# A change to a kernel

A Trainium2 kernel in Tile. Each change is traced through the code before it is run; then its result is given, and at the end why.

## The reference

~~~python
import numpy as np
import jax
import jax.numpy as jnp
def _softmax(x, axis=-1):
    return jax.nn.softmax(x, axis=axis)
def _gelu(x):
    return jax.nn.gelu(x, approximate=True)
def _silu(x):
    return jax.nn.silu(x)
def _sigmoid(x):
    return jax.nn.sigmoid(x)
def _layernorm(x, axis=-1, eps=1e-05):
    m = jnp.mean(x, axis=axis, keepdims=True)
    v = jnp.var(x, axis=axis, keepdims=True)
    return (x - m) / jnp.sqrt(v + eps)
def _scatter_add(tgt, idx, src, axis=0):
    return tgt.at[idx].add(src)
def _segment_sum(src, seg, n):
    return jax.ops.segment_sum(src, seg, n)
kernel_name = 'mk_gnn_preln_d1_gnn_r8_98e71b'
def setup_inputs(seed: int=0):
    np.random.seed(seed)
    _w = jnp.asarray
    def _rec_inputs():
        import jax
        import jax.numpy as jnp
        _gk = jax.random.key(seed)
        x = -0.0005121 + 1.001 * jax.random.normal(jax.random.fold_in(_gk, 1), (12500, 64), jnp.float32)
        _s = jax.random.randint(jax.random.fold_in(_gk, 2), (100000,), 0, 12500, jnp.int32)
        _d = jax.random.randint(jax.random.fold_in(_gk, 3), (100000,), 0, 12500, jnp.int32)
        _loop = jnp.arange(12500, dtype=jnp.int32)
        src = jnp.concatenate([_s, _d, _loop])
        dst = jnp.concatenate([_d, _s, _loop])
        _o = jnp.argsort(dst, stable=True)
        src = src[_o]
        dst = dst[_o]
        edge_weight1 = jax.random.uniform(jax.random.fold_in(_gk, 12), (212500, 1), jnp.float32, 0.0, 0.999999)
        return (x, src, dst, edge_weight1)
    x, src, dst, edge_weight1 = _rec_inputs()
    def _L0_gnn_setup():
        import jax, jax.numpy as jnp
        import numpy as np
        N_NODES = 6250
        N_EDGES = 100000
        NODE_NF = 64
        HIDDEN_NF = 128
        def _linear_params(key, fan_in, fan_out):
            kw, kb = jax.random.split(key)
            bound = 1.0 / np.sqrt(fan_in)
            W = jax.random.uniform(kw, (fan_in, fan_out), minval=-bound, maxval=bound, dtype=jnp.float32)
            b = jax.random.uniform(kb, (fan_out,), minval=-bound, maxval=bound, dtype=jnp.float32)
            return (W, b)
        key = jax.random.key(seed)
        ks = jax.random.split(key, 8)
        h = jax.random.normal(ks[0], (N_NODES, NODE_NF), dtype=jnp.float32)
        row = jax.random.randint(ks[1], (N_EDGES,), 0, N_NODES)
        col = jax.random.randint(ks[2], (N_EDGES,), 0, N_NODES)
        dist = jax.random.uniform(ks[3], (N_EDGES, 1), dtype=jnp.float32)
        eW1, eb1 = _linear_params(ks[4], 2 * NODE_NF + 1, HIDDEN_NF)
        eW2, eb2 = _linear_params(ks[5], HIDDEN_NF, HIDDEN_NF)
        nW1, nb1 = _linear_params(ks[6], HIDDEN_NF + NODE_NF, HIDDEN_NF)
        nW2, nb2 = _linear_params(ks[7], HIDDEN_NF, NODE_NF)
        return {'h': h, 'row': row, 'col': col, 'dist': dist, 'eW1': eW1, 'eb1': eb1, 'eW2': eW2, 'eb2': eb2, 'nW1': nW1, 'nb1': nb1, 'nW2': nW2, 'nb2': nb2}
    _L0_gnn_all = _L0_gnn_setup()
    _L0_gnn_in = {k: v for k, v in _L0_gnn_all.items() if k in ('eW1', 'eb1', 'eW2', 'eb2', 'nW1', 'nb1', 'nW2', 'nb2')}
    del _L0_gnn_all
    return {'x': x, 'src': src, 'dst': dst, 'edge_weight1': edge_weight1, 'L0_gnn_eW1': _L0_gnn_in['eW1'], 'L0_gnn_eb1': _L0_gnn_in['eb1'], 'L0_gnn_eW2': _L0_gnn_in['eW2'], 'L0_gnn_eb2': _L0_gnn_in['eb2'], 'L0_gnn_nW1': _L0_gnn_in['nW1'], 'L0_gnn_nb1': _L0_gnn_in['nb1'], 'L0_gnn_nW2': _L0_gnn_in['nW2'], 'L0_gnn_nb2': _L0_gnn_in['nb2']}
def reference(x, src, dst, edge_weight1, L0_gnn_eW1, L0_gnn_eb1, L0_gnn_eW2, L0_gnn_eb2, L0_gnn_nW1, L0_gnn_nb1, L0_gnn_nW2, L0_gnn_nb2):
    import jax
    import jax.numpy as jnp
    def _L0_gnn_ref(h, row, col, dist, eW1, eb1, eW2, eb2, nW1, nb1, nW2, nb2):
        import jax, jax.numpy as jnp
        import numpy as np
        N_NODES = 6250
        N_EDGES = 100000
        NODE_NF = 64
        HIDDEN_NF = 128
        def _linear_params(key, fan_in, fan_out):
            kw, kb = jax.random.split(key)
            bound = 1.0 / np.sqrt(fan_in)
            W = jax.random.uniform(kw, (fan_in, fan_out), minval=-bound, maxval=bound, dtype=jnp.float32)
            b = jax.random.uniform(kb, (fan_out,), minval=-bound, maxval=bound, dtype=jnp.float32)
            return (W, b)
        edge_in = jnp.concatenate([h[row], h[col], dist], axis=1)
        e = jax.nn.silu(edge_in @ eW1 + eb1)
        e = jax.nn.silu(e @ eW2 + eb2)
        agg = jax.ops.segment_sum(e, row, num_segments=h.shape[0])
        node_in = jnp.concatenate([h, agg], axis=1)
        out = jax.nn.silu(node_in @ nW1 + nb1) @ nW2 + nb2
        return out
    h = jnp.maximum(_layernorm(x, axis=-1), 0.0)
    x = x + _L0_gnn_ref(h, src, dst, edge_weight1, L0_gnn_eW1, L0_gnn_eb1, L0_gnn_eW2, L0_gnn_eb2, L0_gnn_nW1, L0_gnn_nb1, L0_gnn_nW2, L0_gnn_nb2)
    return x
_drawn_inputs = setup_inputs
def setup_inputs(seed=0):
    import zlib
    import numpy as np
    out = dict(_drawn_inputs(seed))
    spreads = {}
    factors = {'edge_weight1': 43.543, 'L0_gnn_eb1': 2.706, 'L0_gnn_nb1': 4.602}
    for name, (base, spread) in spreads.items():
        noise = np.random.default_rng([zlib.crc32(name.encode()), seed]).standard_normal(out[name].shape)
        drawn = base * np.exp(spread * noise) if base else spread * noise
        out[name] = jnp.asarray(drawn.astype(out[name].dtype))
    for name, factor in factors.items():
        out[name] = (out[name] * factor).astype(out[name].dtype)
    return out
~~~

## The kernel

This version passes the check below. Parts that the changes do not touch are left out, as marked.

~~~python
import itertools
from contextlib import ExitStack
import concourse.bass as bass
import concourse.tile as tile
from concourse import mybir
from concourse._compat import with_exitstack
from concourse.masks import make_identity
F32 = mybir.dt.float32
F32R = mybir.dt.float32r
F16 = mybir.dt.float16
BF16 = mybir.dt.bfloat16
I32 = mybir.dt.int32
AF = mybir.ActivationFunctionType
OP = mybir.AluOpType
# ... lines 15 to 17 left out
P = 128
L = 125
WL = 60
STEP = 25
SPAN = 3 * STEP + WL
FEW = 12
HB = 64
BLK = 1024
HALF = BLK // 2
TB = BLK // P
PAIR = 2 * BLK
G = 4
W = 144
# ... lines 31 to 33 left out
ENDS = [P * sum(n for n, _, _ in LEVELS[: w + 1]) for w in range(len(LEVELS))]
SURE = [end - spare for end, (_, _, spare) in zip(ENDS, LEVELS)]
ROWS = ENDS[-1]
CAP = ROWS // P
FIRST = 4
ZP, ZB = 96, 5
# ... lines 40 to 43 left out
def rows_of(ap, parts):
    return bass.AP(tensor=ap.tensor, offset=ap.offset, ap=[[0, parts], [1, ap.shape[-1]]])
def halves(ap):
    return ap.bitcast(F32R)
@with_exitstack
def tile_gnn(ctx: ExitStack, tc: tile.TileContext, x, src, dst, ew, eW1, eb1, eW2, eb2, nW1, nb1, nW2, nb2, out):
    nc = tc.nc
    N, D = x.shape
    H = eW2.shape[0]
    E = src.shape[0]
    assert D == 64 and H == P and N % L == 0
    NB = N // L
    assert NB % G == 0 and NB <= P
    NP = -(-E // PAIR)
# ... lines 58 to 63 stand in the diff
    zeros = const.tile([ZP, P * G * W // ZP], F32, name="zeros")
    nc.gpsimd.memset(zeros, 0.0)
    quads = q[: NB * ROWS, :].rearrange("(b s) w -> b (s w)", s=G * ROWS)
    fills = [
        (w, B, r)
        for w, (_, _, spare) in enumerate(LEVELS)
# ... lines 70 to 74 left out
    def fill(w, B, r):
        part = quads[B : B + ZB, r * G * W : min(r + P, ENDS[w]) * G * W].rearrange("b (r n) -> r b n", r=ZP)
        i = nc.scalar.dma_start(part, zeros[:, None, : part.shape[-1]].to_broadcast(list(part.shape))).ins
        for group in ("rows", "loads"):
            tc.declare_no_dep(i, group=group, reason="rows of ranks that lie before the empty slots")
        tc.add_to_no_dep_group(f"fills{w}", i)
        filled[w].append(i.name)
    def rows16(dma, to, of):
# ... lines 83 to 89 stand in the diff
    fp1 = feeding.enter_context(tc.tile_pool(name="fp1", bufs=1, side="right"))
    lp = listing.enter_context(tc.tile_pool(name="lists", bufs=1, side="right"))
    xss = [fp1.tile([P, CH, D], F32, name=f"xs{i}") for i in range(3)]
    x0 = lp.tile([P, NE, D], F32, name="x0")
# ... lines 94 to 154 stand in the diff
    w1n = const.tile([P, H], F32, name="w1n")
# ... lines 156 to 161 stand in the diff
    nc.vector.tensor_scalar(plus, part, HB - 0.5, None, op0=OP.is_gt)
    nc.vector.scalar_tensor_tensor(same, plus, -float(HB), part, op0=OP.mult, op1=OP.add)
    row = const.tile([P, 2], F32, name="row")
    nc.vector.tensor_copy(row[:, 0:1], same)
    nc.vector.tensor_scalar(row[:, 1:2], plus, float(STEP), None, op0=OP.mult)
    nc.vector.tensor_scalar(plus, same, float(WL + 2), None, op0=OP.is_equal)
# ... lines 168 to 174 stand in the diff
    nc.vector.tensor_scalar(since, diff, 0.5, float(G), op0=OP.is_lt, op1=OP.mult)
    earlier = const.tile([P, TB, TB], BF16, name="earlier")
# ... lines 177 to 186 stand in the diff
    rowsD = const.tile([P, NT, 2, HALF], BF16, name="rowsD")
    tb0 = dram.tile([P * NE, 2 * H], F32, name="tb0")
    tb00 = dram.tile([P * G, 2 * H], F32, name="tb00")
    ta_buckets, tb_buckets = (t.rearrange("(l b) f -> l b f", b=NB) for t in (ta, tb))
    def product(s, hr, ps, tag, to):
        abs_ = []
        for a in range(2):
# ... lines 194 to 216 stand in the diff
            for g in range(2):
                nc.gpsimd.dma_start(win[at : at + 3, g, a], three2)
    for xs in xss:
        nc.gpsimd.memset(xs, 0.0)
    w2 = const.tile([P, H], F32, name="w2")
    w1g = const.tile([P, H], F32, name="w1g")
    w2n = const.tile([P, D], F32, name="w2n")
    nb1c = const.tile([P, 1], F32, name="nb1c")
    nb2b = const.tile([P, D], F32, name="nb2b")
# ... lines 226 to 232 left out
        nc.gpsimd.dma_start(nb1c, bass.AP(tensor=nb1.tensor, offset=nb1.offset, ap=[[1, P], [1, 1]]))
# ... lines 234 to 245 left out
    def nodes(B, xr, zo, ps, sb, tag, bank=None, then=()):
# ... lines 247 to 263 left out
        os_ = sb.tile([L, G, D], F32, name="os")
        nc.vector.tensor_tensor(os_, o, xr, op=OP.add)
        for more in then:
            nc.vector.tensor_copy(bank, more())
        yield
        rows16(nc.sync.dma_start, out_rows[:, b : b + G, :], os_)
    NQ, NA, NO = 4, 3, 5
    ld = ctx.enter_context(tc.tile_pool(name="ld", bufs=3))
    wk = ctx.enter_context(tc.tile_pool(name="wk", bufs=2))
# ... lines 273 to 287 stand in the diff
        nc.tensor.matmul(misc, before, none[:, 0:1].to_broadcast([P, G * P]), start=True, stop=True)
        nc.vector.tensor_scalar(numbers, nodes1[:, :NB], -1.0, None, op0=OP.add)
        nc.vector.tensor_copy(spots, nodes1)
        zone = const.tile([P, NB], F32, name="zone")
        nc.vector.tensor_scalar(zone, nodes1[:, :NB], -(0.5 + G / 2), 1.0 / G, op0=OP.add, op1=OP.mult)
# ... lines 293 to 312 stand in the diff
        def spread(s):
            if s < nblocks:
                p, g = s // 2, s % 2
# ... lines 316 to 322 stand in the diff
                table, end = (tb0, NE * P) if s < EARLY else (tb, NB * P)
                if s < 2 * FIRST_PAIRS:
                    table, end = tb00, G * P
                assert s < EARLY or len(done_b) == NB // G
                if g == 0:
                    of = identb[:, p % HB :: HB][:, :, None].to_broadcast([P, 2, HB])
                    nc.scalar.copy(sels[p % NW].rearrange("p (a m) -> p a m", a=2), of)
                    at = nc.sync.value_load(base_i[:, p : p + 1], min_val=0, max_val=end - SPAN)
                    for a in range(2):
                        rows = table[bass.ds(at, SPAN), :]
                        of = [[2 * H, WL], [4 * STEP * H, 2], [1, 2 * H]]
# ... lines 334 to 340 stand in the diff
            for _ in before_count.pop(s, ()):
                pass
            win, pick = blk[s]
            p, g = s // 2, s % 2
            def picked():
                bc = lists.pop(s)
                nc.vector.scalar_tensor_tensor(halves(pick), bc, same, extras[p % 2][:, g], op0=OP.is_equal, op1=OP.add)
            n = min(BLK, E - s * BLK)
            mine = bkt[:, g * TB : (g + 1) * TB, p]
# ... lines 350 to 354 left out
            for k, m, at in shape:
                if k * m:
                    nc.vector.tensor_tensor(
                        oh[:k, at : at + m],
                        numbers[:k, None, :].to_broadcast([k, m, NB]),
                        mine[:k, at : at + m, None].to_broadcast([k, m, NB]),
                        op=OP.is_equal,
                    )
            each = wk.tile([P, NB], BF16, name="each")
            with nc.allow_low_precision("whole numbers up to eight"):
                nc.vector.tensor_reduce(each, oh.rearrange("p t b -> p b t"), AX.X, OP.add)
            spread(s)
            yield
            if s:
# ... lines 369 to 376 stand in the diff
            nc.vector.tensor_tensor(
                alike, mine[:, :, None].to_broadcast(wide), mine[:, None, :].to_broadcast(wide), op=OP.is_equal
            )
            nc.vector.tensor_tensor(terms[:, :, NB:], alike, earlier, op=OP.mult)
            yield
            nc.vector.tensor_tensor(terms[:, :, :NB], oh, upto[:, None, :].to_broadcast([P, TB, NB]), op=OP.mult)
            rank = wk.tile([P, TB], F32, name="rank")
            nc.vector.tensor_reduce(rank, terms, AX.X, OP.add)
# ... lines 385 to 392 stand in the diff
            limits = [(SURE[w] + 0.1, OP.is_gt) for w in ready_at if s + 1 == ready_at[w]]
            closed = s + 1 == nblocks or needed[s + 1] != needed[s]
            if closed:
                limits.append((SURE[needed[s]] - 0.1, OP.is_lt))
            if s + 1 == nblocks:
                limits.append((ROWS + 0.1, OP.is_gt))
            for limit, op in limits:
                u = wk.tile([1, NB + 1], F32, name="u")
                nc.vector.tensor_tensor(u[:, :NB], upto[:1], zone[:1], op=OP.subtract)
# ... lines 402 to 414 left out
        def send(s):
            p, g = s // 2, s % 2
            win, pick = blk.pop(s)
# ... lines 418 to 420 left out
            to = ranked.pop(s)
            places = locE[:, g * TB : (g + 1) * TB, p].rearrange("p (a i t) -> p i t a", a=2, i=2)
            for i in range(2):
# ... lines 424 to 440 left out
                for ts, k in same:
                    at = places[:, i, ts, :k]
                    nc.scalar.copy(qs[:, ts, :k, H:], at[:, :, :, None].to_broadcast(list(at.shape) + [W - H]))
                for a in range(2):
                    for t in range(2 * i, 2 * i + 2):
# ... lines 446 to 460 left out
                            for zeroed in filled[w] if s >= ready_at[w] else []:
                                tc.add_manual_dep(ins, zeroed, AFTER)
                        tc.add_to_no_dep_group("rows", ins)
                        tc.add_to_no_dep_group(f"rows{needed[s]}", ins)
                        last_rows[s] = ins
                yield
        last_rows = {}
        def send_all(s0, s1):
            for s in range(s0, s1):
                load(s + 2)
# ... lines 471 to 477 stand in the diff
                    pending[needed[s]] -= j == PIECES - 1
                    yield
                if s + 1 == nblocks:
                    pending[needed[s]] -= 1
                    yield
        batches = [(w, B, n) for w, (n, _, _) in enumerate(LEVELS) for B in range(NB // G)]
        steps = [(w, B, n, g) for w, B, n in batches for g in range(n)]
        PIECES = 1 + TB // G
        pending = [needed.count(w) for w in range(len(LEVELS))]
# ... lines 487 to 489 left out
        def fetch(i):
# ... lines 491 to 494 left out
            at = B * G * ROWS + G * (ENDS[c] - n * P)
# ... lines 496 to 516 left out
        def of(k):
# ... lines 518 to 529 left out
        def s_pt(k):
# ... lines 531 to 537 left out
            for b, same in itertools.groupby(range(G), lambda t: tiles[t][1]):
                same = list(same)
                cols = slice(same[0], same[-1] + 1)
                for i in range(2):
                    nc.tensor.matmul(
# ... lines 543 to 547 left out
                        skip_group_check=True,
# ... lines 549 to 593 left out
        def s_add(k):
# ... lines 595 to 603 left out
            if c == len(LEVELS) - 1:
# ... lines 605 to 607 left out
                tails.append(nodes(B, *node_in[B], mm, ndp[1], "mm", bank, then))
        tails, node_in = [], {}
        turn = [
            (s_pt, 1), (s_add, -2), None, (s_bias, 1), (s_p2, 0), (s_one, 3), None, (s_turn, 2), (s_one_t, 2), None, (s_seg, -1), None,
        ]
        hooks = sum(1 for s in turn if s is None)
        def norm(xs, n):
            xs = xs[:, :n, :]
            wide = [P, n, D]
# ... lines 617 to 623 stand in the diff
            var = fp.tile([P, NE], F32, name="var")[:, :n]
            nc.vector.tensor_reduce(var, xs, AX.X, OP.add)
            nc.vector.tensor_scalar(var, var, 1.0 / D, EPS, op0=OP.mult, op1=OP.add)
            nc.scalar.activation(var, var, AF.Sqrt)
            yield
            nc.vector.reciprocal(var, var)
            nc.vector.scalar_tensor_tensor(xs, cen, 0.0, var[:, :, None].to_broadcast(wide), op0=OP.max, op1=OP.mult)
            yield
        def turned(xs, g):
            ht = mm.tile([P, G // 2, P], F32, name="ht", tag="mm")
            for i in range(G // 2):
                nc.tensor.transpose(
                    ht[:, i, :], xs[:, g + 2 * i : g + 2 * i + 2, :].rearrange("p j d -> p (j d)"), ident
                )
            hr = fp.tile([P, G // 2, P], F32, name="hr")
            nc.scalar.copy(hr, ht)
            return hr
        def first_rows(g):
# ... lines 642 to 648 stand in the diff
            for to in ([tb00.rearrange("(p j) f -> p j f", j=G)] if g == 0 else []) + [rows]:
                nc.sync.dma_start(to, got.rearrange("p g k h -> p g (k h)"))
            yield
        def loaded(b0, n, xs):
            for part_ in (slice(0, 112), slice(112, L)):
                nc.sync.dma_start(xs[part_, :n, :], x_rows[part_, b0 : b0 + n, :])
            yield
        def normed(b0, n, xs):
            yield from norm(xs, n)
            yield
            ready.add(b0)
        def products(b0, g, xs):
            assert b0 in ready
            b = b0 + g
# ... lines 663 to 669 stand in the diff
                half = slice(a * D, (a + 1) * D)
                nc.tensor.matmul(zo[a], w1n[half, :], hr[half, :, :L], start=True, stop=True)
            for a in range(2):
                nc.scalar.copy(zos.rearrange("p (i a l) -> p i a l", a=2, l=L)[:, :, a], zo[a])
            yield
            nc.sync.dma_start(own[:, b // G, :], zos)
# ... lines 676 to 682 stand in the diff
            yield
        def turns(todo, width):
            todo, doing = [x if type(x) is tuple else (None, x) for x in todo], []
            while todo or doing:
                if todo and len(doing) < width and (todo[0][0] is None or todo[0][0] in ready):
                    doing.append(todo.pop(0)[1])
                for d in list(doing):
                    if next(d, 0) == 0:
# ... lines 691 to 699 stand in the diff
            )
            nc.vector.tensor_scalar(
# ... lines 702 to 727 stand in the diff
            yield
            nc.vector.tensor_scalar(t[:, of], sf[:, of], 0.5 - NB / 2, 1.0 / NB, op0=OP.add, op1=OP.mult)
            nc.vector.tensor_scalar(t[:, of], t[:, of], float(3 * 2**22), None, op0=OP.add)
            nc.vector.tensor_scalar(t[:, of], t[:, of], -float(3 * 2**22), None, op0=OP.add)
# ... lines 732 to 749 stand in the diff
            fv, low = f.rearrange("p t g e -> p (t g) e"), lo.rearrange("p t g -> p (t g)")
            for i, (op, sign, limit) in enumerate(((OP.max, 1.0, WL - 0.5), (OP.min, -1.0, 0.5))):
                for j in range(2 * NT):
                    nc.vector.tensor_reduce(ends[:, i, j : j + 1], fv[:, j : j + 1, :], AX.X, op)
                    yield
                nc.vector.tensor_tensor(ends[:, i, :], ends[:, i, :], low, op=OP.subtract)
                nc.vector.tensor_scalar(ends[:, i, :], ends[:, i, :], sign, limit, op0=OP.mult, op1=OP.is_gt)
                yield
            nc.vector.tensor_reduce(bad[:, 0:1], ends.rearrange("p i g -> p (i g)"), AX.X, OP.max)
            yield
        def groups():
            starts = list(range(0, NB, CH))
            size = lambda b0: min(CH, NB - b0)
            of = [(b0, size(b0), xss[i % len(xss)]) for i, b0 in enumerate(starts)]
            todo = [loaded(*of[0]), loaded(*of[1]), normed(*of[0])]
            for i, b0 in enumerate(starts):
                if i + 2 < len(starts):
                    todo.append((b0, loaded(*of[i + 2])))
                todo += [(b0, products(b0, g, of[i][2])) for g in range(0, size(b0), G)]
                if i + 1 < len(starts):
                    todo.insert(len(todo) - size(b0) // G + 1, normed(*of[i + 1]))
            return todo
# ... lines 772 to 812 stand in the diff
        lda = work.enter_context(tc.tile_pool(name="lda", bufs=NA))
        ones_ = work.enter_context(tc.tile_pool(name="ones", bufs=NO))
        ndp = []
        pieces = send_all(2 * FIRST, nblocks)
        LEAD = 3 * PIECES
        total = PIECES * (nblocks - 2 * FIRST)
        goal_of = lambda w: min(PIECES * (LEVELS[w][1] - 2 * FIRST) + LEAD, total)
# ... lines 820 to 828 left out
        first = -3
# ... lines 830 to 838 left out
        at = 0
        ending = [(s_add, -2), (s_seg, -1), None, None, (s_add, -1), None, None]
        for k in range(first, len(steps) + 1):
            for s in turn if k < len(steps) else ending:
                if s is None:
                    w, _, n, g = steps[min(max(k, 0), len(steps) - 1)]
# ... lines 845 to 873 left out
    with tc.If(flag > 0):
        general_sums(tc, N, E, NB, H, src, dst, ew, ta, tb, aggT, eW1[2 * D : 2 * D + 1, :], eb1, w2, ident, ones, eb2r, part)
        with tc.tile_pool(name="fin", bufs=2) as fin, tc.tile_pool(name="fps", bufs=4, space=PSUM) as fps:
# ... lines 877 to 879 left out
def general_sums(tc, N, E, NB, H, src, dst, ew, ta, tb, aggT, w1d_row, eb1, w2, ident, ones, eb2r, part):
# ... lines 881 to 883 left out
    with ExitStack() as ctx:
        gd = ctx.enter_context(tc.tile_pool(name="gd", bufs=1, space=DRAM))
        gc = ctx.enter_context(tc.tile_pool(name="gc", bufs=1))
        gw = ctx.enter_context(tc.tile_pool(name="gw", bufs=1))
# ... lines 888 to 900 left out
        before = gc.tile([P, P], F32, name="before")
        nc.vector.tensor_scalar(before, diff, 0.0, None, op0=OP.is_lt)
        spare = gc.tile([P, 1], F32, name="spare")
        nc.vector.tensor_scalar(spare, part, float(N), None, op0=OP.add)
        def tile_of(at, n):
# ... lines 906 to 915 left out
            for k, (idx, table) in enumerate(((si, ta[:]), (di, tb[:]))):
                got = gw.tile([P, 2 * H], F32, name=f"got{k}")
# ... lines 918 to 925 left out
            sf = gw.tile([P, 1], F32, name="gsf")
# ... lines 927 to 935 left out
            to = gw.tile([P, 1], F32, name="gto")
# ... lines 937 to 951 left out
            add = gw.tile([P, H], F32, name="gadd")
# ... lines 953 to 994 left out
~~~

## The check

Each version is built for the chip and then run in the instruction-level simulator with its race detector on. The run must end, and the outputs must be finite and agree with the reference within bounds. A version can fail by a data race, a semaphore race, a deadlock, NaN or inf, wrong values, a read of memory that it has not written, or a refusal by the build. The simulator fills memory that was never written with NaN and refuses most reads of bytes that still belong to an earlier tile. Tile gives a tile its slot at its first write; tiles of one tag take their slots in the order in which the code first writes them, while other ready work may be reordered; a deadlock over slots is found when the kernel is built.

## Change 1, to the kernel above

~~~diff
--- before.py
+++ after.py
@@ -58,6 +58,12 @@
     LAST = E - (NP - 1) * PAIR
     PAD = PAIR - LAST
     assert LEVELS[-1][1] == -(-E // BLK) and PAD < BLK and PAD % FEW == 0 and (-PAD) % HALF >= FEW
+    work = ExitStack()
+    work.enter_context(
+        tc.manual_schedule(
+            engines={mybir.EngineType.PE, mybir.EngineType.DVE, mybir.EngineType.Activation, mybir.EngineType.SP}
+        )
+    )
     const = ctx.enter_context(tc.tile_pool(name="const", bufs=1))
     dram = ctx.enter_context(tc.tile_pool(name="dram", bufs=1, space=DRAM))
     q = dram.tile([(NB * CAP + 1) * P, W], F32, name="q")
@@ -83,7 +89,7 @@
         for part in (slice(0, 112), slice(112, L)):
             dma(to[part], of[part])
     CH = 12
-    NE, EARLY, FIRST_PAIRS = 16, 30, 2
+    NE, EARLY, FIRST_PAIRS = 16, 30, 3
     x_rows = x.rearrange("(l b) d -> l b d", b=NB)
     feeding, listing = ExitStack(), ExitStack()
     fp = feeding.enter_context(tc.tile_pool(name="fp", bufs=3, side="right"))
@@ -94,61 +100,16 @@
     srcR = lp.tile([NP, PAIR], I32, name="srcR")
     NT = -(-NP // HB)
     dstR = lp.tile([P, NT, 2, HALF], I32, name="dstR")
-    firstR = lp.tile([P, NT], I32, name="firstR")
     sf, t = (lp.tile([NP, PAIR], F32, name=n) for n in ("sf", "t"))
     f = lp.tile([P, NT, 2, HALF], F32, name="f")
     lo = lp.tile([P, NT, 2], F32, name="lo")
     ewR, ewH = (lp.tile([NP, PAIR], F32, name=n) for n in ("ewR", "ewH"))
-    nc.vector.memset(srcR[96:NP, LAST:], N)
-    nc.vector.memset(ewR[96:NP, LAST:], 0.0)
-    nc.vector.memset(firstR, 0)
-    for a in range(2):
-        nc.vector.memset(dstR[a * HB + HB // 2 : (a + 1) * HB, NT - 1], (2 + a) * STEP)
-    ones = const.tile([1, P], F32, name="ones")
-    nc.vector.memset(ones, 1.0)
-    warm = const.tile([1, 1], F32, name="warm")
-    nc.scalar.activation(warm, ones[:, 0:1], AF.Sqrt)
-    for j0, j1 in ((0, G), (G, NE)):
-        nc.sync.dma_start(x0[:, j0:j1], x[j0 * P : j1 * P, :].rearrange("(p j) d -> p j d", j=j1 - j0))
-    vec = lambda v, lo_, n, m: bass.AP(tensor=v.tensor, offset=v.offset + lo_, ap=[[m, n], [1, m]])
-    three = lp.tile([3, H], F32, name="three")
-    three2 = lp.tile([3, 2, H], F32, name="three2")
-    nc.scalar.dma_start(three[0:2, :], rows_of(eW1[2 * D : 2 * D + 1, :], 2))
-    nc.scalar.dma_start(three[2:3, :], rows_of(eb1, 1))
-    for to, v, queue in ((srcR, src, nc.sync), (ewR, ew, nc.scalar)):
-        for p0, p1 in ((0, 96), (96, NP - 1)):
-            queue.dma_start(to[p0:p1, :], vec(v, p0 * PAIR, p1 - p0, PAIR))
-        queue.dma_start(to[NP - 1 : NP, :LAST], vec(v, (NP - 1) * PAIR, 1, LAST))
-    shown = lambda p0, n, lo_, dims: bass.AP(tensor=dst.tensor, offset=dst.offset + p0 * PAIR + lo_, ap=[[PAIR, n]] + dims)
-    MORE = LAST - BLK - HALF
-    for T in range(NT):
-        for a in range(2):
-            whole = min(HB, NP - T * HB) - (a == 1 and T == NT - 1)
-            for n0, n1 in ((0, HB // 2), (HB // 2, HB)):
-                n1 = min(n1, whole)
-                of = shown(T * HB + n0, n1 - n0, a * HALF, [[BLK, 2], [1, HALF]])
-                nc.sync.dma_start(dstR[a * HB + n0 : a * HB + n1, T], of)
-            n = min(HB, NP - T * HB)
-            nc.scalar.dma_start(firstR[a * HB : a * HB + n, T : T + 1], shown(T * HB, n, 0, [[1, 1]]))
-    at = HB + NP - 1 - (NT - 1) * HB
-    nc.sync.dma_start(dstR[at : at + 1, NT - 1, 0], shown(NP - 1, 1, HALF, [[1, HALF]]))
-    nc.sync.dma_start(dstR[at : at + 1, NT - 1, 1, :MORE], shown(NP - 1, 1, BLK + HALF, [[1, MORE]]))
-    last = bass.AP(tensor=dst.tensor, offset=dst.offset + E - FEW, ap=[[PAD, 1], [0, PAD // FEW], [1, FEW]])
-    nc.scalar.dma_start(dstR[at : at + 1, NT - 1, 1, MORE:].rearrange("p (r e) -> p r e", e=FEW), last)
     ident = const.tile([P, P], F32, name="ident")
     make_identity(nc, ident)
-    identb = const.tile([P, P], BF16, name="identb")
-    nc.vector.tensor_copy(identb, ident)
     part_i = const.tile([P, 1], I32, name="part_i")
     nc.gpsimd.iota(part_i, pattern=[[0, 1]], base=0, channel_multiplier=1)
-    part = const.tile([P, 1], F32, name="part")
-    nc.vector.tensor_copy(part, part_i)
-    part1 = const.tile([P, 1], F32, name="part1")
-    nc.vector.tensor_scalar(part1, part, 1.0, None, op0=OP.add)
     nodes_i = const.tile([P, L], I32, name="nodes_i")
     nc.gpsimd.iota(nodes_i, pattern=[[1, L]], base=1, channel_multiplier=0)
-    nodes1 = const.tile([P, L], F32, name="nodes1")
-    nc.vector.tensor_copy(nodes1, nodes_i)
     diff = const.tile([P, P], I32, name="diff")
     nc.gpsimd.iota(diff, pattern=[[1, P]], base=0, channel_multiplier=-1)
     w1 = const.tile([P, 2, H], F32, name="w1")
@@ -156,6 +117,60 @@
     for a in range(2):
         half = slice(a * D, (a + 1) * D)
         nc.gpsimd.dma_start(w1[half, :, :], eW1[: 2 * D, :].rearrange("(s k) f -> k s f", s=2))
+    NW = 3
+    wins = [const.tile([P, 2, 2, 2, H], F32, name=f"win{i}") for i in range(NW)]
+    sels = [const.tile([P, P], BF16, name=f"sel{i}") for i in range(NW)]
+    nc.gpsimd.memset(wins[0], 0.0)
+    nc.gpsimd.memset(srcR[96:NP, LAST:], N)
+    nc.gpsimd.memset(ewR[96:NP, LAST:], 0.0)
+    for a in range(2):
+        for g in range(2):
+            nc.gpsimd.memset(dstR[a * HB + HB // 2 : (a + 1) * HB, NT - 1, g], (a + 2 * g) * STEP)
+    for win in wins[1:]:
+        nc.gpsimd.memset(win, 0.0)
+    vec = lambda v, lo_, n, m: bass.AP(tensor=v.tensor, offset=v.offset + lo_, ap=[[PAIR, n], [1, m]])
+    MORE = LAST - BLK - HALF
+    def load_x0(j0, j1):
+        nc.sync.dma_start(x0[:, j0:j1], x[j0 * P : j1 * P, :].rearrange("(p j) d -> p j d", j=j1 - j0))
+    def load_sources(h):
+        at = h * BLK
+        for p0, p1, n in ((0, 96, BLK), (96, NP - 1, BLK), (NP - 1, NP, min(BLK, LAST - at))):
+            nc.sync.dma_start(srcR[p0:p1, at : at + n], vec(src, p0 * PAIR + at, p1 - p0, n))
+    def load_weights():
+        for p0, p1, n in ((0, 96, PAIR), (96, NP - 1, PAIR), (NP - 1, NP, LAST)):
+            nc.sync.dma_start(ewR[p0:p1, :n], vec(ew, p0 * PAIR, p1 - p0, n))
+    def load_destinations(T):
+        n, end = min(HB, NP - T * HB), T == NT - 1
+        for a in range(2):
+            for g in range(2):
+                at = g * BLK + a * HALF
+                whole = n - (end and a == 1 and g == 1)
+                nc.sync.dma_start(dstR[a * HB : a * HB + whole, T, g], vec(dst, T * HB * PAIR + at, whole, HALF))
+        if end:
+            at = HB + n - 1
+            nc.sync.dma_start(dstR[at : at + 1, T, 1, :MORE], vec(dst, (NP - 1) * PAIR + BLK + HALF, 1, MORE))
+            last = bass.AP(tensor=dst.tensor, offset=dst.offset + E - FEW, ap=[[PAD, 1], [0, PAD // FEW], [1, FEW]])
+            nc.sync.dma_start(dstR[at : at + 1, T, 1, MORE:].rearrange("p (r e) -> p r e", e=FEW), last)
+    three = lp.tile([3, H], F32, name="three")
+    three2 = lp.tile([3, 2, H], F32, name="three2")
+    ew0 = lp.tile([2 * 2, HALF], F32, name="ew0")
+    ew0s = [lp.tile([2 * 2, HALF], F32, name=f"ew0{i}") for i in range(2)]
+    nc.scalar.dma_start(three[0:2, :], rows_of(eW1[2 * D : 2 * D + 1, :], 2))
+    nc.scalar.dma_start(three[2:3, :], rows_of(eb1, 1))
+    nc.scalar.dma_start(ew0, bass.AP(tensor=ew.tensor, offset=ew.offset, ap=[[HALF, 4], [1, HALF]]))
+    load_x0(0, G)
+    load_destinations(0)
+    load_sources(0)
+    ones = const.tile([1, P], F32, name="ones")
+    nc.vector.memset(ones, 1.0)
+    warm = const.tile([1, 1], F32, name="warm")
+    nc.scalar.activation(warm, ones[:, 0:1], AF.Sqrt)
+    none = const.tile([P, NB], BF16, name="none")
+    nc.vector.memset(none, 0.0)
+    bad = const.tile([P, 2], F32, name="bad")
+    nc.vector.memset(bad, 0.0)
+    part = const.tile([P, 1], F32, name="part")
+    nc.vector.tensor_copy(part, part_i)
     flag_i = const.tile([1, 1], I32, name="flag_i")
     same = const.tile([P, 1], F32, name="same")
     plus = const.tile([P, 1], F32, name="plus")
@@ -168,7 +183,19 @@
     nc.vector.scalar_tensor_tensor(same, plus, -1e6, same, op0=OP.mult, op1=OP.add)
     extras = [const.tile([P, 2, HALF], F32, name=f"extra{i}") for i in range(2)]
     for extra in extras:
-        nc.vector.tensor_copy(extra, plus[:, :, None].to_broadcast([P, 2, HALF]))
+        nc.scalar.copy(extra, plus[:, :, None].to_broadcast([P, 2, HALF]))
+    twice = lp.tile([P, P], F32, name="twice")
+    nc.vector.tensor_copy(
+        twice.rearrange("k (a m) -> k a m", a=2), ident[:, None, :HB].to_broadcast([P, 2, HB])
+    )
+    nodes1 = const.tile([P, L], F32, name="nodes1")
+    nc.vector.tensor_copy(nodes1, nodes_i)
+    identb = const.tile([P, P], BF16, name="identb")
+    nc.vector.tensor_copy(identb, ident)
+    less = const.tile([P, P], F32, name="less")
+    nc.vector.tensor_scalar(halves(less), ident, -1.0, None, op0=OP.mult)
+    part1 = const.tile([P, 1], F32, name="part1")
+    nc.vector.tensor_scalar(part1, part, 1.0, None, op0=OP.add)
     before = const.tile([P, P], BF16, name="before")
     nc.vector.tensor_scalar(before, diff, 0.5, float(G), op0=OP.is_gt, op1=OP.mult)
     since = const.tile([P, P], BF16, name="since")
@@ -177,10 +204,6 @@
     nc.vector.memset(earlier, 0.0)
     for j in range(1, TB):
         nc.vector.memset(earlier[:, j, :j], float(G))
-    none = const.tile([P, NB], BF16, name="none")
-    nc.vector.memset(none, 0.0)
-    bad = const.tile([P, 2], F32, name="bad")
-    nc.vector.memset(bad, 0.0)
     ta = dram.tile([P * NB, 2 * H], F32, name="ta")
     tb = dram.tile([P * NB, 2 * H], F32, name="tb")
     ews = dram.tile([2, NP, 2, 2, HALF], F32, name="ews")
@@ -194,23 +217,23 @@
             half = slice(a * D, (a + 1) * D)
             ab = ps.tile([P, G // 2, H], F32, name="ab", tag=tag)
             for i in range(G // 2):
-                nc.tensor.matmul(ab[:, i], hr[half, i, :], w1[half, s, :], start=True, stop=True)
+                nc.tensor.matmul(
+                    ab[:, i], hr[half, i, :], w1[half, s, :], start=i == 0, stop=False, skip_group_check=True
+                )
             abs_.append(ab)
         to = to.rearrange("l (i a) k h -> l a k i h", a=2)
         for a in range(2):
             nc.scalar.copy(halves(to[:, a, 0]), abs_[a])
-        yield
         for a in range(2):
-            nc.vector.tensor_tensor(to[:, a, 1], abs_[a], to[:, a, 0], op=OP.subtract)
+            nc.tensor.matmul(
+                abs_[a], halves(less), halves(to[:, a, 0]), start=False, stop=True, skip_group_check=True
+            )
+        for a in range(2):
+            nc.scalar.copy(halves(to[:, a, 1]), abs_[a])
     own = dram.tile([P, NB // G, G * L], F32, name="own")
     bkt = const.tile([P, 2 * TB, NP], BF16, name="bkt")
     locE = const.tile([P, 2 * TB, NP], BF16, name="locE")
     base_i = const.tile([1, NT * HB], I32, name="base_i")
-    NW = 3
-    wins = [const.tile([P, 2, 2, 2, H], F32, name=f"win{i}") for i in range(NW)]
-    sels = [const.tile([P, P], BF16, name=f"sel{i}") for i in range(NW)]
-    for win in wins:
-        nc.vector.memset(win, 0.0)
     def last_rows_of(win):
         for a in range(2):
             at = a * HB + WL
@@ -273,15 +296,10 @@
     cnt = ctx.enter_context(tc.tile_pool(name="cnt", bufs=1))
     qsp = ctx.enter_context(tc.tile_pool(name="qs", bufs=8))
     top = ctx.enter_context(tc.tile_pool(name="to", bufs=6))
-    with ExitStack() as work:
+    with work:
         mm = work.enter_context(tc.tile_pool(name="mm", bufs=4, space=PSUM))
         p2p = work.enter_context(tc.tile_pool(name="p2", bufs=2, space=PSUM))
         sgp = work.enter_context(tc.tile_pool(name="sg", bufs=1, space=PSUM))
-        work.enter_context(
-            tc.manual_schedule(
-                engines={mybir.EngineType.PE, mybir.EngineType.DVE, mybir.EngineType.Activation, mybir.EngineType.SP}
-            )
-        )
         misc = sgp.tile([P, G * P], F32, name="misc")
         upto, numbers, spots = misc[:, :NB], misc[:, NB : 2 * NB], misc[:, 2 * NB : 2 * NB + L]
         bank = misc[:, : G * L]
@@ -293,20 +311,13 @@
         nc.vector.tensor_scalar(zone, zone, float(3 * 2**22), None, op0=OP.add)
         nc.vector.tensor_scalar(zone, zone, -float(3 * 2**22), None, op0=OP.add)
         nc.vector.scalar_tensor_tensor(zone, zone, float(ROWS * G - G), numbers, op0=OP.mult, op1=OP.add)
-        nc.vector.tensor_copy(upto, zone)
         blk, lists, ranked, summed = {}, {}, {}, {}
         nblocks = -(-E // BLK)
         needed = [min(w for w, (_, end, _) in enumerate(LEVELS) if s < end) for s in range(nblocks)]
         def load_rows(s):
             if s < nblocks:
                 p, g = s // 2, s % 2
-                if s == 0:
-                    for i, v in enumerate((ewH, ewR)):
-                        for a in range(2):
-                            at = a * HB + WL + i
-                            of = v[0:1].rearrange("p (g a e) -> p g a e", g=2, a=2)[:, :, a]
-                            nc.sync.dma_start(extras[0][at : at + 1], of)
-                elif g == 0:
+                if g == 0:
                     for a in range(2):
                         at = a * HB + WL
                         nc.sync.dma_start(extras[p % 2][at : at + 2], ews[:, p, :, a])
@@ -316,7 +327,7 @@
                 bc = mm.tile([P, HALF], F32, name="bc", tag="mm")
                 nc.tensor.matmul(bc, sels[p % NW], rowsD[:, p // HB, g], start=True, stop=True)
                 lists[s] = bc
-        def load(s):
+        def load(s, rows=True):
             if s < nblocks:
                 p, g = s // 2, s % 2
                 win = wins[p % NW]
@@ -334,7 +345,8 @@
                         of = bass.AP(tensor=rows.tensor, offset=rows.offset + 2 * a * STEP * H, ap=of)
                         nc.sync.dma_start(win[a * HB : a * HB + WL, :, a].rearrange("p g k h -> p g (k h)"), of)
                 blk[s] = [win[:, g], ld.tile([P, HALF], F32, name="pick")]
-            load_rows(s + 1)
+            if rows:
+                load_rows(s + 1)
         def count(s):
             if s >= nblocks:
                 return
@@ -369,8 +381,7 @@
                 counted(s - 1)
             nc.tensor.matmul(upto, before, each, start=False, stop=True, skip_group_check=True)
             summed[s] = each
-            if s:
-                picked()
+            picked()
             terms = cnt.tile([P, TB, NB + TB], F32, name="terms")
             alike = cnt.tile([P, TB, TB], BF16, name="alike")
             wide = [P, TB, TB]
@@ -385,8 +396,6 @@
             to = top.tile([P, TB], I32, name="to")
             nc.vector.tensor_scalar(to[:, : -(-n // P)], rank[:, : -(-n // P)], float(NB * ROWS), None, op0=OP.min)
             ranked[s] = to
-            if not s:
-                picked()
             yield
         def counted(s):
             nc.tensor.matmul(upto, since, summed.pop(s), start=False, stop=True, skip_group_check=True)
@@ -467,11 +476,14 @@
         last_rows = {}
         def send_all(s0, s1):
             for s in range(s0, s1):
-                load(s + 2)
+                load(s + 2, s != 1)
                 i, rest = divmod(s - FILL0, FILL_EACH)
                 if rest == 0 and 0 <= i < len(fills):
                     fill(*fills[i])
-                for j, _ in enumerate(itertools.zip_longest(send(s), count(s + 1))):
+                if s == 0:
+                    for _ in send(s):
+                        pass
+                for j, _ in enumerate(itertools.zip_longest(send(s) if s else (), count(s + 1))):
                     if s + 1 == nblocks and j == 1:
                         counted(s)
                         flagged()
@@ -617,7 +629,7 @@
             mean = fp.tile([P, NE], F32, name="mean")[:, :n]
             nc.vector.tensor_reduce(mean, xs, AX.X, OP.add)
             nc.vector.tensor_scalar(mean, mean, 1.0 / D, None, op0=OP.mult)
-            cen = fp1.tile([P, NE, D], F32, name="cen")[:, :n]
+            cen = fp1.tile([P, CH, D], F32, name="cen")[:, :n]
             nc.vector.tensor_tensor(cen, xs, mean[:, :, None].to_broadcast(wide), op=OP.subtract)
             nc.scalar.activation(xs, cen, AF.Square)
             yield
@@ -642,7 +654,7 @@
             hr = turned(x0, g)
             yield
             got = fp.tile([P, G, 2, H], F32, name="got", tag="rows")
-            yield from product(1, hr, mm, "mm", got)
+            product(1, hr, mm, "mm", got)
             yield
             j0, j1 = (0, G) if g == 0 else (G, NE)
             rows = tb0[j0 * P : j1 * P, :].rearrange("(p j) f -> p j f", j=j1 - j0)[:, g - j0 : g - j0 + G, :]
@@ -663,7 +675,7 @@
             hr = turned(xs, g)
             yield
             rows_a = fp.tile([P, G, 2, H], F32, name="rows_a", tag="rows")
-            yield from product(0, hr, mm, "mm", rows_a)
+            product(0, hr, mm, "mm", rows_a)
             zos = fp1.tile([P, G * L], F32, name=f"zos{b // G % 2}")
             zo = [mm.tile([P, G // 2, L], F32, name="zo", tag="mm") for _ in range(2)]
             for a in range(2):
@@ -676,7 +688,7 @@
             nc.sync.dma_start(ta_buckets[:, b : b + G, :], rows_a.rearrange("p g k h -> p g (k h)"))
             done_a.append(b // G)
             got = fp.tile([P, G, 2, H], F32, name="got", tag="rows")
-            yield from product(1, hr, mm, "mm", got)
+            product(1, hr, mm, "mm", got)
             yield
             nc.sync.dma_start(tb_buckets[:, b : b + G, :], got.rearrange("p g k h -> p g (k h)"))
             done_b.append(b // G)
@@ -691,9 +703,9 @@
                         doing.remove(d)
                     else:
                         yield
-        def destinations():
-            lim = lp.tile([P, NT], F32, name="lim")
-            more = lp.tile([P, 1], F32, name="more")
+        lim = lp.tile([P, NT], F32, name="lim")
+        more = lp.tile([P, 1], F32, name="more")
+        def limits():
             nc.vector.memset(lim, float(NB * P - SPAN))
             nc.vector.tensor_scalar(
                 lim[:, 0:1], row[:, 0:1], EARLY / 2 - 0.5, float((NB - NE) * P), op0=OP.is_gt, op1=OP.mult
@@ -702,26 +714,25 @@
                 more, row[:, 0:1], FIRST_PAIRS - 0.5, float((NE - G) * P), op0=OP.is_gt, op1=OP.mult
             )
             nc.vector.scalar_tensor_tensor(lim[:, 0:1], lim[:, 0:1], float(G * P - SPAN), more, op0=OP.add, op1=OP.add)
-            yield
-            nc.scalar.copy(f[:, 0], dstR[:, 0])
-            yield
-            base = lp.tile([P, NT], F32, name="base")
-            nc.vector.tensor_copy(base, firstR)
-            nc.vector.tensor_tensor(base, base, lim, op=OP.min)
-            lot = mm.tile([1, NT, P], F32, name="lot", tag="mm")
-            for T in range(NT):
-                nc.tensor.transpose(lot[:, T, :], base[:, T : T + 1], ident)
-            nc.vector.tensor_scalar(lo[:, :, 0], base, row[:, 1:2], None, op0=OP.add)
-            nc.vector.tensor_scalar(lo[:, :, 1], lo[:, :, 0], float(2 * STEP), None, op0=OP.add)
-            yield
-            nc.scalar.copy(base_i.rearrange("p (t r) -> p t r", r=HB), lot[:, :, :HB])
-            for T in range(NT):
-                if T:
-                    nc.scalar.copy(f[:, T], dstR[:, T])
-                nc.vector.tensor_tensor(
-                    rowsD[:, T], f[:, T], lo[:, T, :, None].to_broadcast([P, 2, HALF]), op=OP.subtract
-                )
-                yield
+        def destinations(T):
+            firstf = fp.tile([P, 1], F32, name="firstf")
+            nc.scalar.copy(firstf, dstR[:, T, 0, 0:1])
+            first = mm.tile([P, 1], F32, name="first", tag="mm")
+            nc.tensor.matmul(first, twice, firstf, start=True, stop=True)
+            yield
+            base = fp.tile([P, 1], F32, name="base")
+            nc.vector.tensor_tensor(base, first, lim[:, T : T + 1], op=OP.min)
+            lot = mm.tile([1, P], F32, name="lot", tag="mm")
+            nc.tensor.transpose(lot, base, ident)
+            nc.vector.tensor_scalar(lo[:, T, 0:1], base, row[:, 1:2], None, op0=OP.add)
+            nc.vector.tensor_scalar(lo[:, T, 1:2], lo[:, T, 0:1], float(2 * STEP), None, op0=OP.add)
+            yield
+            nc.scalar.copy(base_i[:, T * HB : (T + 1) * HB], lot[:, :HB])
+            yield
+            nc.scalar.copy(f[:, T], dstR[:, T])
+            yield
+            nc.vector.tensor_tensor(rowsD[:, T], f[:, T], lo[:, T, :, None].to_broadcast([P, 2, HALF]), op=OP.subtract)
+            yield
         def sources(h):
             of = slice(h * BLK, (h + 1) * BLK)
             nc.scalar.copy(sf[:, of], srcR[:, of])
@@ -732,18 +743,26 @@
             yield
             nc.vector.scalar_tensor_tensor(sf[:, of], t[:, of], -float(NB), sf[:, of], op0=OP.mult, op1=OP.add)
             yield
-            for v, to in ((sf, bkt), (t, locE)):
+            for v, to in ((t, locE), (sf, bkt)):
                 for k0 in range(h * TB, (h + 1) * TB, 4):
                     tr = mm.tile([P, 4, NP], F32, name="tr", tag="mm")
                     for k in range(4):
                         nc.tensor.transpose(tr[:, k, :], v[:, (k0 + k) * P : (k0 + k + 1) * P], ident[:NP, :NP])
                     nc.scalar.add(to[:, k0 : k0 + 4, :], tr, 1.0 if to is locE else 0.0)
                     yield
+        def first_weights():
+            nc.scalar.copy(halves(ew0s[0]), ew0)
+            yield
+            nc.vector.tensor_tensor(ew0s[1], ew0, ew0s[0], op=OP.subtract)
+            for i in range(2):
+                nc.scalar.dma_start(ews[i, 0].rearrange("g a e -> (g a) e"), ew0s[i])
+            yield
         def edge_weights():
-            nc.scalar.copy(halves(ewH), ewR)
-            nc.gpsimd.tensor_tensor(ewR, ewR, ewH, op=OP.subtract)
+            nc.vector.tensor_tensor(ewR, ewR, ewH, op=OP.subtract)
             for i, v in enumerate((ewH, ewR)):
-                nc.gpsimd.dma_start(ews[i], v.rearrange("p (g a e) -> p g a e", g=2, a=2))
+                nc.scalar.dma_start(ews[i, 1:], v[1:].rearrange("p (g a e) -> p g a e", g=2, a=2))
+            load_rows(2)
+            load_rows(4)
             yield
         def checks():
             ends = lp.tile([P, 2, 2 * NT], F32, name="ends")
@@ -772,41 +791,47 @@
         done_a, done_b, ready = [], [], set()
         with listing:
             todo = groups()
-            lists_, rows_, src0, src1, weights = destinations(), norm(x0, NE), sources(0), sources(1), edge_weights()
+            lists_, rows_, src0, src1 = destinations(0), norm(x0[:, :G], G), sources(0), sources(1)
             made = [first_rows(g) for g in range(0, NE, G)]
-            before_count = {1: src1}
-            count0 = count(0)
-            next(lists_)
-            next(rows_)
-            next(src0)
+            before_count = {1: src1, 2: edge_weights()}
+            firstw = first_weights()
             nc.vector.tensor_copy(halves(three2[:, 0, :]), three)
             nc.vector.tensor_tensor(three2[:, 1, :], three, three2[:, 0, :], op=OP.subtract)
             last_rows_of(wins[0])
-            order = [rows_, rows_, made[0], src0, made[0], src0, weights, lists_, made[0], made[0], src0, src0, lists_]
-            order += [lists_, src0, src0]
+            limits()
+            order = [rows_, lists_, rows_, firstw, lists_, src0, rows_, made[0], src0, firstw, lists_, made[0], src0]
+            order += [lists_, made[0], lists_]
             for part_ in order:
                 next(part_)
+            nc.vector.tensor_copy(upto, zone)
             load(0)
             load_rows(0)
-            for part_ in (count0, lists_, src1, count0):
-                next(part_)
+            load(1, rows=False)
+            load_sources(1)
+            load_weights()
+            for _ in src0:
+                pass
+            for _ in count(0):
+                pass
+            load_destinations(1)
+            load_x0(G, NE)
+            for _ in range(2):
+                list(todo.pop(0))
             for win in wins[1:]:
                 last_rows_of(win)
             later_weights()
+            rest = turns(todo, 3)
+            feed = itertools.chain(norm(x0[:, G:], NE - G), turns(made[1:], 2), destinations(1))
+            feed = itertools.chain(feed, itertools.islice(rest, 40), checks(), rest)
+            for i, _ in enumerate(send_all(0, 2 * FIRST)):
+                if i == 0:
+                    nc.scalar.copy(halves(ewH), ewR)
+                for _ in range(0 if i < PIECES else 2 if i < 2 * PIECES else 4):
+                    next(feed, None)
             for _ in range(2):
                 p2 = p2p.tile([P, G, H], F32, name="p2")
                 nc.tensor.matmul(p2, ones, b2f[0:1], start=True, stop=True)
                 nc.scalar.copy(b2f, p2)
-            for _ in count0:
-                pass
-            for _ in range(2):
-                list(todo.pop(0))
-            load(1)
-            rest = turns(todo, 3)
-            feed = itertools.chain(turns(made[1:], 2), itertools.islice(rest, 40), checks(), rest)
-            for i, _ in enumerate(send_all(0, 2 * FIRST)):
-                for _ in range(2 if i < PIECES else 4):
-                    next(feed, None)
         aggp = ctx.enter_context(tc.tile_pool(name="aggp", bufs=1))
         aggT = aggp.tile([P, NB, L], F32, name="aggT")
         ld2 = work.enter_context(tc.tile_pool(name="ld2", bufs=NQ))
~~~

### Trace

1. Hunks in order.
 - `manual_schedule` for PE, DVE, ACT and SP opens before the pools.
 - `FIRST_PAIRS` goes from 2 to 3.
 - `firstR` goes. Loads become functions, `vec` gets row stride `PAIR`, and memsets of `srcR`, `ewR`, `dstR` and `wins` move to gpsimd.
 - New tiles are `ew0`, `ew0s`, `twice`, `less`, `firstf` and `first`. Several constants move.
 - `product` subtracts on PE in PSUM and no longer yields.
 - `tensor_copy(upto, zone)` moves. `load_rows(0)` reads `ews`, and `load` gets `rows`.
 - `picked()` is unconditional, and `send(0)` runs before `count(1)`.
 - `cen` shrinks to `CH`. `limits`, `destinations(T)` and `first_weights` are new or split, and `edge_weights` changes.
 - The start-up order and the feed change.

2. Padding and loads. NP = 104, LAST = 212500 − 103·2048 = 1556, PAD = 492, MORE = 20, NT = 2.
 - `load_sources(0)` writes columns 0..1023. `load_sources(1)` writes 1024..2047, with 532 columns for row 103. The gpsimd memset of rows 96..103 from column 1556 fills the rest, and it comes earlier in the code.
 - `dstR` at T = 1 has n = 40. Rows 0..39 are loaded, except a = g = 1, which loads 39 rows and then row 39 as 20 + 41·12 = 512 elements. The memset covers rows 32..63 of each half, so every partition is written.

3. Does the padding value still fit its window? `lo` is base + a·25 + g·50. The memset value is `(a + 2 * g) * STEP`, and the base of a padding row comes from a = 0, g = 0, which is 0. The difference is 0, inside 0..WL, so `checks` does not raise the flag.

4. First destinations. `first = twice.T @ firstf`, with `twice[k, a*64+m] = ident[k, m]`, gives `firstf[m]` in both halves. All 128 contracted values are finite by step 2, so no NaN enters. `first` is the only PSUM input of the DVE minimum. `lim` is written by `limits()`, called before `order`.

5. FIRST_PAIRS = 3. Blocks 0..5 read `tb00`, 512 rows, with `max_val` 512 − 135 = 377. `more` is nonzero only for pairs above 2.5, so pairs 0..2 have limit 377. Pair 2 starts at edge 4096, near node 241 at 17 edges a node. This agrees.

6. Generator counts in `order`.
 - `rows_` is taken three times, and `norm` has three yields, so `x0[:, :G]` is normalised before `made[0]` starts.
 - `made[0]` is taken three times: transpose, product, then the DMA into `tb00` and `tb0`.
 - `lists_` is taken five times, the last issuing `rowsD`. `base_i` is written on the third.
 - `firstw` is taken twice, and the second issues both `ews[i, 0]` writes.
 
 Thus `load(0)` and `load_rows(0)` have every source written earlier. `for _ in src0` drains before `count(0)`, so the swapped order of `locE` and `bkt` does no harm.

7. Edge weights. `ew0` row k = 2g + a holds offset 512k, the layout of `(g a e)`. `ews[:, 0, :, a]` puts the high part on row `at` and the low on `at + 1`, like the removed block. The later write covers `ews[i, 1:]`, so all of `ews` is produced. `ewH` is written at i = 0, and `edge_weights` runs at the start of `count(2)` during trip s = 1, after it.

8. Which `load_rows` calls are skipped? `load(1, rows=False)` skips 2, and `load(3, s != 1)` skips 4. `edge_weights` issues exactly 2 and 4. Row 4 overwrites `extras[0]` after `picked` of blocks 0 and 1 was emitted. Row 6 comes from `load(5)` in trip 3, after `count(3)` last read `extras[1]`.

9. Does `rows = table[...]` inside `load` clobber the flag? It does when g = 0. Then s + 1 is odd and `load_rows` has nothing to do. The two False calls have g = 1, where that branch is not entered. The clobbering changes no access.

10. `product`. Each `ab` is 1 KiB in its own bank. By the Trainium skill's PSUM page, `first_mm` clears the bits of the whole bank on the written quadrants. So i = 0 clears and writes columns 0..127, and i = 1 without the flag overwrites clear columns 128..255. ACT reads the high part, then `less` adds −high where bits are set, leaving ab − high. `less` and `to[:, a, 0]` are written as F32R, and −1 is exact. The output has 256 columns, within a bank.

11. Is the ACT read with `stop=False` a fault? The same page says that a synchronised read of a partial sum in the middle of a group is allowed and that `last_mm` has no effect. `skip_group_check=True` stands on these matmuls. Tile orders PE write, ACT read, PE write, ACT read. The row group of a = 1 and the full-height `less` matmul share a bank, but the ACT copy stands between them, so they do not overlap.

12. `upto`. The matmul into `misc` with `start=True` sets the bits. The copy of `zone` now follows `order` and precedes `count(0)`. No printed matmul into `misc` falls between, so accumulation adds onto the seed.

13. Slots in program order. `mm` has four. `bc` is held from `spread` to `picked`, across a yield where up to four feed calls run. `ht`, the two `ab`, the two `zo` and `tr` are each released by instructions emitted within their own call, `first` and `lot` on their next call. Removing the yield from `product` keeps `ab` from being held across calls. At most `bc` and `first`, or `bc` and `lot`, are held over one, with others recycling behind earlier instructions. Tag `rows` has three: `rows_a` is sent by SP before that generator writes `got`. No cycle arises.

14. Feed. Each trip of `send_all` gives PIECES = 3 yields, s = 0 included through `count(1)`. Calls total 0 for i = 0..2, 6 for i = 3..5, and 4 each after. `norm` takes 3, `made[1:]` 9 and `destinations(1)` 5. `load(6)`, the first reader of `tb0`, comes at s = 4 after 30 calls, and `tb0` is complete at call 12. The listing phase has 6 + 72 = 78 calls; `checks` ends at 17 + 40 + 11 = 68. So `f`, `lo` and `twice` are used before `lp` closes. What drains `rest` later is left out; `products` now has fewer yields, so fewer calls are needed.

15. Remaining items.
 - `cen` of 12 rows serves n = 4 and n = 12.
 - `limits` inside the counting code is a local list there and does not hide the function.
 - `last_rows_of(wins[1:])` precedes `load(2)`, and `wins` are memset before their DMAs.
 - `manual_schedule` closes before the `ctx` pools; gpsimd instructions depend only on code emitted earlier.
 - New space is about 6 KiB in `lists` and 0.5 KiB in `const`, less 1 KiB of `cen`. The total cannot be formed from the printed lines.

16. Weighing. No step led to a failure. The riskiest new access is the PSUM continuation in `product`, closed by `start=i == 0` on a private bank with the ACT read ordered between the matmuls. Next is the `tb0` read by `load(6)`, closed by the call count. What remains is the unseen space total and the check's view of the open group. The forecast is a pass.

Verdict before the run: it passes the check (chance of passing: 79 in 100).

### Result

The version passed the check.

## Why change 1 passed

A near version produced NaN or inf:

~~~text
NonfiniteError: ews_181 has 2048 nan elements, 100%
~~~

From that version to this one:

~~~diff
--- before.py
+++ after.py
@@ -477,5 +477,5 @@
         def send_all(s0, s1):
             for s in range(s0, s1):
-                load(s + 2)
+                load(s + 2, s != 1)
                 i, rest = divmod(s - FILL0, FILL_EACH)
                 if rest == 0 and 0 <= i < len(fills):
@@ -762,5 +762,6 @@
             for i, v in enumerate((ewH, ewR)):
                 nc.scalar.dma_start(ews[i, 1:], v[1:].rearrange("p (g a e) -> p g a e", g=2, a=2))
-            pass
+            load_rows(2)
+            load_rows(4)
             yield
         def checks():
~~~

The place that could most easily break is the order of the `ews` traffic. `edge_weights` writes `ews[i, 1:]` only when `before_count` pops it at the start of `count(2)`, in trip s = 1. In that trip `load(s + 2, s != 1)` comes first.

In the near version the line was `load(s + 2)`, so `load(3)` called `load_rows(4)` and read `ews[:, 2, :, a]` before any write to pair 2. That read has 2·2·512 = 2048 elements, matching "2048 nan elements, 100%". The message prints no index; p = 2 is inferred from the code.

The passing version skips that call and issues `load_rows(2)` and `load_rows(4)` in `edge_weights`, right after the two writes. Pair 0 is safe because `first_weights` writes `ews[i, 0]` inside `order`, before `load_rows(0)`.

The near version also lacked `load_rows(2)`, since `load(1, rows=False)` skips it. Pair 1 would then have used the initial contents of `extras[1]`, finite but without edge weights; not run.

The rule comes from the code's emission order plus the checker's NaN fill of unwritten memory. `picked` for blocks 0 and 1 precedes the new `load_rows(4)`, so `extras[0]` is not overwritten early.

On a chip. No chip run of this version is shown, and a pass in the simulator leaves that open.

The trace in hindsight. The forecast was right. Steps 7 and 8 decided it: the writes fall in `count(2)`, calls 2 and 4 are skipped, and `edge_weights` issues exactly those two. Step 16 ranked `product` and the `tb0` read as riskiest, while the near run broke at `ews`, which steps 7 and 8 had closed.

Step 15's "about 6 KiB in `lists`" omits `twice`: `ew0` and `ew0s` make 6 KiB, `twice` another 0.5, so 6.5. Recounting the feed (3, 9, 5, 40, 11 steps; 30 calls before `load(6)`; 78 in all) confirms step 14.

The result settles the open space total and the check's view of the unfinished PSUM group. What drains `rest` later and the total space rested on left-out lines.

To carry over. When a DRAM staging buffer's producer is moved into a later generator, list every prefetch that reads it, including reads one call ahead, and check that each is emitted after the write and still issued exactly once.
